# A change to a kernel

A Trainium2 kernel in raw Bass. Each change is traced through the code before it is run; then its result is given, and at the end why.

## The inputs

From the reference program:

~~~python
kernel_name = 'mk_seq_preln_d2_jaxref_r4_0e266a'
~~~

The reference program's inputs, by name, type and shape:

~~~text
L0_attn_x: float32 [1, 4096, 256]
L0_attn_Wk: float32 [64, 256]
L0_attn_Wv: float32 [64, 256]
L0_attn_Wq: float32 [64, 256]
L0_attn_fast_alpha: float32 []
L0_attn_slow_alpha: float32 []
L0_attn_nm_w1: float32 [128, 64]
L0_attn_nm_b1: float32 [128]
L0_attn_nm_w2: float32 [64, 128]
L0_attn_nm_b2: float32 [64]
L0_attn_ir_w1: float32 [64, 256]
L0_attn_ir_b1: float32 [64]
L0_attn_ir_w2: float32 [1, 64]
L0_attn_ir_b2: float32 [1]
L0_attn_pw: float32 [3, 256]
L0_attn_Wo: float32 [256, 64]
L0_attn_norm_w: float32 [64]
L0_ffn_w_router: float32 [256, 8]
L0_ffn_w1: float32 [8, 256, 1024]
L0_ffn_b1: float32 [8, 1024]
L0_ffn_w2: float32 [8, 1024, 256]
L0_ffn_b2: float32 [8, 256]
L1_attn_time_decay: float32 [256]
L1_attn_time_first: float32 [256]
L1_attn_W_tm: float32 [256, 768]
L1_attn_g1: float32 [256]
L1_attn_b1: float32 [256]
L1_attn_tmk: float32 [1, 1, 256]
L1_attn_tmv: float32 [1, 1, 256]
L1_attn_tmr: float32 [1, 1, 256]
L1_attn_W_cm: float32 [256, 1024]
L1_attn_W_cp: float32 [1024, 256]
L1_attn_g2: float32 [256]
L1_attn_b2: float32 [256]
L1_attn_cmk: float32 [1, 1, 256]
L1_attn_cmr: float32 [1, 1, 256]
L1_ffn_w1_w: float32 [1024, 256]
L1_ffn_w1_s: float32 [1024]
L1_ffn_w2_w: float32 [1024, 256]
L1_ffn_w2_s: float32 [1024]
L1_ffn_h1_w: float32 [1024, 1024]
L1_ffn_h1_s: float32 [1024]
L1_ffn_h2_w: float32 [1024, 1024]
L1_ffn_h2_s: float32 [1024]
L1_ffn_w3_w: float32 [256, 1024]
L1_ffn_w3_s: float32 [256]
~~~

## The kernel

This version passes the check below. Parts that the changes do not touch are left out, as marked.

~~~python
import concourse.bass as bass
from concourse import mybir
from contextlib import ExitStack
S, D, DS, HID, NE = 4096, 256, 64, 1024, 8
CH = 128
NC = S // CH
KT = D // 128
BT = 512
NB = S // BT
CPB = BT // CH
PJ = 3 * DS + 3
LOGIT = 0.8472978603872034
# ... lines 13 to 17 left out
        self.eng, self.sem, self.done, self.here, self.at = eng, sem, 0, 0, None
# ... lines 19 to 22 left out
        self.at, self.per, self.here = i, per, 0
# ... lines 24 to 26 left out
        self.at, self.here = None, 0
# ... lines 28 to 35 left out
def build(nc, A):
    fp32, f32r, i32, u32 = mybir.dt.float32, mybir.dt.float32r, mybir.dt.int32, mybir.dt.uint32
    ALU, ACT, AX = mybir.AluOpType, mybir.ActivationFunctionType, mybir.AxisListType
    ds = bass.ds
    ctx = ExitStack()
    with ctx:
# ... lines 42 to 55 left out
        def sb(name, shape, dt=fp32, to=None):
            return (to or ctx).enter_context(nc.sbuf_tensor(name, shape, dt))
# ... lines 58 to 60 left out
        one_m = sb("one_m", [128, 128])
# ... lines 62 to 79 left out
        WP = sb("WP", [128, NC, 256], to=pz)
        pa = ctx.enter_context(ExitStack())
        PR = sb("PR", [128, NC, 200], to=pa)
# ... lines 83 to 85 left out
        ir1T = sb("ir1T", [128, KT, DS], to=pa)
        ir2T = sb("ir2T", [DS, 1], to=pa)
        nm1T = sb("nm1T", [DS, 2 * DS], to=pa)
        nm2T = sb("nm2T", [2 * DS, DS], to=pa)
        wroT = sb("wroT", [128, KT, NE], to=pa)
        woT = sb("woT", [DS, D], to=pa)
        woN = sb("woN", [DS, D], to=pa)
        b_ir1 = sb("b_ir1", [DS, 1], to=pa)
        b_nm1 = sb("b_nm1", [2 * DS, 1], to=pa)
        b_nm2 = sb("b_nm2", [DS, 1], to=pa)
        normw = sb("normw", [DS, 1], to=pa)
        scal = sb("scal", [128, 4], to=pa)
        st = sb("st", [128, NC, 6], to=pa)
        mv = sb("mv", [128, NC, 2], to=pa)
        zt = sb("zt", [128, 2, D], to=pa)
        zT = sb("zT", [128, KT, BT], to=pa)
        vT = sb("vT", [DS, BT], to=pa)
        gT = sb("gT", [DS, BT], to=pa)
        hT = sb("hT", [128, BT], to=pa)
        maskL = sb("maskL", [128, 2, 2, 128], to=pa)
        maskQ = sb("maskQ", [128, 2, 128], to=pa)
        pw_s = sb("pw_s", [128, 2, 132], to=pa)
        lam = sb("lam", [128, 2], to=pa)
        rev = sb("rev", [128, 2], to=pa)
# ... lines 110 to 124 stand in the diff
        nsC = Lv[0:DS, 3072:3073]
        z1T = sb("z1T", [128, 2, KT, 128], to=pa)
        LG = sb("LG", [128, NC, NE], to=pa)
        big = sb("big", [128, NC, DS], to=pa)
        rt = sb("rt", [128, 6, NC, NE], to=pa)
        top8 = sb("top8", [128, NC, 8], to=pa)
        idx8 = sb("idx8", [128, NC, 8], u32, to=pa)
        iota8 = sb("iota8", [128, NC, NE], to=pa)
        base8 = sb("base8", [128, NE], to=pa)
        tri = sb("tri", [128, 128], to=pa)
        cnt8 = sb("cnt8", [128, 4, NE], to=pa)
        ckS = sb("ckS", [128, 1], to=pa)
        ckr = sb("ckr", [128, CK], f32r, to=pa)
        zero = sb("zero", [128, 4 * D], to=pa)
        B = [bank(f"bank{i}") for i in range(8)]
        ld_x, ld_w, ld_s = sem("x_loaded"), sem("weights_loaded"), sem("scalars_loaded")
        consts = sem("constants_ready")
        d_st, p_st = sem("vector_steps"), sem("pool_steps")
        steps = Steps(None, d_st)
        z_rdy, zT_rdy = sem("z_ready"), sem("zT_ready")
        pj_ps, pj_out = sem("projection_in_psum"), sem("projection_taken")
        ti_ps, gT_rdy, vT_rdy = sem("vT_irT_in_psum"), sem("gT_ready"), sem("vT_ready")
        hd_ps, hd_rdy, nu_ps, nu_out = sem("nm_hidden_in_psum"), sem("nm_hidden_ready"), sem("nu_imp_in_psum"), sem("nu_imp_taken")
        sq_rdy, sq_done = sem("sqrt_wanted"), sem("sqrt_done")
        kq_rdy, kqt_ps, kqt_rdy = sem("kq_ready"), sem("kqT_in_psum"), sem("kqT_ready")
        g_ps, l_rdy = sem("gram_in_psum"), sem("L_ready")
        sq_ps, sq_cp = sem("square_in_psum"), sem("square_taken")
        ap_ps, ap_rdy = sem("LX_in_psum"), sem("X_ready")
        yt_ps, yt_rdy = sem("YT_in_psum"), sem("YT_ready")
        w_ps, w_rdy, f_rdy, pp_ps, pp_rdy = (sem("Yf_in_psum"), sem("w_ready"), sem("state_ready"), sem("pred_in_psum"), sem("pred_taken"))
        ub_rdy, ub_ps, ns_rdy, nst_ps, o_rdy, ot_ps, oT_rdy, wo_ps, wo_out = (
            sem("u_copied"), sem("u_rows_in_psum"), sem("ns_ready"), sem("nsT_back_in_psum"), sem("o_ready"),
            sem("oT_in_psum"), sem("oT_ready"), sem("attn_out_in_psum"), sem("x1_ready"))
        z1_rdy, z1_ps, z1T_rdy, lg_ps = (sem("z1_ready"), sem("z1T_in_psum"), sem("z1T_ready"),
                                        sem("logits_in_psum"))
        rk_rdy, rk_ps, scat = sem("mask_ready"), sem("ranks_in_psum"), sem("rows_scattered")
        cp_w = sem("ffn_weights_copied")
        ck_ld, ck_st = [sem(f"check_loaded_{q}") for q in range(2)], sem("check_steps")
        NCK = WORDS // (128 * CK)
        assert NCK % 2 == 0 and WORDS == NCK * 128 * CK
        zf = sem("zeros_stored")
# ... lines 166 to 171 stand in the diff
        block = pblk.enter_context(nc.Block())
        @block.sync
        def _(sp):
            sp.dma_start(x_tok[:, :, :], x_tok_d).then_inc(ld_x, 16)
            col = lambda a: a.rearrange("(p o) -> p o", o=1)
            for dst, src in ((wcat, A["wcatT"]), (wvT, A["wvT"]), (ir1T, A["ir1T"]), (wroT, A["wroT"])):
                sp.dma_start(dst[:, :, :], src.rearrange("(k p) n -> p k n", p=128)).then_inc(ld_w, 16)
            for dst, src in ((ir2T, A["ir2T"]), (nm1T, A["nm1T"]), (nm2T, A["nm2T"]), (woT, A["woT"]),
                             (b_ir1, col(A["ir_b1"])), (b_nm1, col(A["nm_b1"])), (b_nm2, col(A["nm_b2"])),
                             (normw, col(A["norm_w"]))):
                sp.dma_start(dst[:, :], src).then_inc(ld_w, 16)
            for n, a in enumerate((A["fast_alpha"], A["slow_alpha"], A["ir_b2"])):
                sp.dma_start(scal[:, n:n + 1], a.rearrange("(o n) -> o n", o=1).broadcast_to([128, 1])).then_inc(ld_s, 16)
            for n in raw:
                sp.dma_start(raw[n], A["ffn_" + n]).then_inc(cp_w, 16)
            sp.wait_ge(consts, 2)
            for d_ in (z1_d, ym_d):
                v = d_.rearrange("(a p r) d -> a p (r d)", p=128, r=4)
                for a in range(ZF):
                    sp.dma_start(v[a], zero[:, :]).then_inc(zf, 16)
        RSTD, RK, RQ, US, P0, P1, P2, UN, QKD, RO, IMP, T0, T1, T2, T3, RST1 = range(16)
        @block.gpsimd
        def _(pool):
            go = Steps(pool, p_st)
            go(nc.gpsimd.memset(ident[:, :], 0.0))
            nc.gpsimd.memset(one_m[:, :], 1.0)
# ... lines 198 to 215 left out
                pool.dma_start(ckb(q), words[q]).then_inc(ck_ld[q], 16)
            def check(i, q):
                c = i * 2 + q
                k_ = ckb(q)
                pool.wait_ge(ck_ld[q], i * 16 + 16)
                for n, (dst, a, b_, op) in enumerate((
                        (ckr[:, :], k_, one_m[:, 0:1].broadcast_to([128, CK]), ALU.mult),
                        (k_, k_, f32(ckr[:, :]), ALU.subtract),
                        (k_, k_, ckS[:, 0:1].broadcast_to([128, CK]), ALU.mult),
                        (k_, k_, k_, ALU.mult),
                        (lowb[:, :], lowb[:, :], k_, ALU.add))):
                    P.tensor_tensor(dst, a, b_, op).then_inc(ck_st, 1)
                    pool.wait_ge(ck_st, c * 5 + (n + 3))
            def checks(i):
                for q in range(2):
                    check(i, q)
                    pool.dma_start(ckb(q), words[ds(i * 2 + (2 + q), 1)].rearrange("o p n -> (o p) n")).then_inc(ck_ld[q], 16)
            EARLY = 8
            with pool.Fori(0, EARLY) as i:
                checks(i)
            pool.wait_ge(mk_cp, 2)
            with pool.Fori(0, NC // 4) as h:
                for p in range(2):
# ... lines 239 to 246 stand in the diff
            for q in range(2):
                check(NCK // 2 - 1, q)
        @block.vector
        def _(dve):
            V = nc.vector
            go = steps.on(dve)
            def row(t, c):
                return t[:, ds(c, 1), :].rearrange("p o d -> p (o d)")
            def ln_stats():
                for c in range(NC):
                    last = V.bn_stats(st[:, c, :], x_tok[:, c, :])
                go(last)
                for c in range(NC):
                    last = V.bn_aggr(mv[:, c, :], st[:, c, :])
                go(last)
                V.tensor_scalar(small[:, T0, :], mv[:, :, 1], 1e-5, None, ALU.add).then_inc(sq_rdy, 1)
            dve.sem_inc(nu_out, 2)
            dve.sem_inc(pj_out, 2)
            dve.wait_ge(ld_x, 16)
            ln_stats()
            dve.wait_ge(ld_s, 48)
            dve.wait_ge(consts, 2)
            for m in range(2):
                al = scal[:, m:m + 1]
                go(V.tensor_scalar(beta[:, m:m + 1], al, -1.0, 1.0, ALU.mult, ALU.add))
                V.memset(pw_s[:, m, 0:1], 0.0)
                go(V.tensor_tensor_scan(pw_s[:, m, 1:129], al.broadcast_to([128, 128]), ident[:, :], 0.0,
                                        ALU.mult, ALU.add))
                V.tensor_copy(maskQ[:, m, :], pw_s[:, m, 0:128])
                V.tensor_copy(rev[:, m:m + 1], pw_s[:, m, 128:129])
                V.tensor_scalar(maskL[:, m, 1, :], pw_s[:, m, 0:128], beta[:, m:m + 1], None,
                                ALU.mult).then_inc(mk_rdy, 1)
# ... lines 279 to 285 stand in the diff
            dve.wait_ge(ld_w, 16 * 12)
            go(V.tensor_scalar(woN[:, :], woT[:, :], normw[:, :], None, ALU.mult))
            dve.wait_ge(sq_done, 1)
            go(V.reciprocal(small[:, RSTD, :], small[:, T0, :]))
            with dve.Fori(0, NB) as b:
                for j in range(CPB):
                    c = b * CPB + j
                    dve.wait_ge(zt_free, c + 1)
                    V.tensor_scalar(zt[:, j % 2, :], row(x_tok, c), row(mv, c)[:, 0:1],
                                    small[:, RSTD, ds(c, 1)], ALU.subtract, ALU.mult).then_inc(z_rdy, 1)
                dve.wait_ge(ti_ps, b + 1)
                V.tensor_copy(vT[:, :], B[4][0:DS, :]).then_inc(vT_rdy, 1)
                for h in range(2):
                    dve.wait_ge(pj_ps, 2 * b + (h + 1))
                    V.tensor_copy(PR[:, ds(b * CPB + 2 * h, 2), 0:PJ],
                                  B[2 + h][:, 0:400].rearrange("p (j n) -> p j n", j=2)[:, :, 0:PJ]).then_inc(pj_out, 1)
                dve.wait_ge(nu_ps, b + 1)
                V.tensor_scalar(NU[:, ds(b * BT, BT)], B[4][0:DS, :], b_nm2[:, :], None, ALU.add).then_inc(nu_out, 1)
                V.tensor_copy(small[:, IMP, ds(b * CPB, CPB)], B[5][:, 0:CPB]).then_inc(nu_out, 1)
            dve.wait_ge(pj_out, 2 * NB + 2)
            dve.wait_ge(nu_out, 2 * NB + 2)
            go(V.tensor_scalar(small[:, US, :], small[:, IMP, :], scal[:, 2:3], 0.0, ALU.add, ALU.is_gt))
            for dst, o in ((RK, 0), (RQ, 2 * DS)):
                go(V.tensor_tensor(big[:, :, :], PR[:, :, pj(o)], PR[:, :, pj(o)], ALU.mult))
                go(V.tensor_reduce(small[:, dst, :], big[:, :, :], AX.X, ALU.add))
            go(V.tensor_tensor(small[:, T2, :], PR[:, :, PJ - 3], PR[:, :, PJ - 2], ALU.max))
            go(V.tensor_tensor(small[:, T2, :], small[:, T2, :], PR[:, :, PJ - 1], ALU.max))
            for n in range(3):
                last = V.tensor_tensor(small[:, P0 + n, :], PR[:, :, PJ - 3 + n], small[:, T2, :], ALU.subtract)
            last.then_inc(sq_rdy, 1)
            dve.wait_ge(sq_done, 2)
            go(V.tensor_tensor(small[:, T2, :], small[:, P0, :], small[:, P1, :], ALU.add))
            go(V.tensor_tensor(small[:, T2, :], small[:, T2, :], small[:, P2, :], ALU.add))
            go(V.reciprocal(small[:, T3, :], small[:, T2, :]))
            for n in range(3):
                V.tensor_tensor(small[:, P0 + n, :], small[:, P0 + n, :], small[:, T3, :], ALU.mult)
            for dst, o in ((RK, 0), (RQ, 2 * DS)):
                go(V.tensor_scalar(small[:, dst, :], small[:, dst, :], 1e-12, None, ALU.max))
                go(V.reciprocal(small[:, dst, :], small[:, dst, :]))
                go(V.tensor_tensor(PR[:, :, pj(o)], PR[:, :, pj(o)],
                                   small[:, dst, :].rearrange("p (c o) -> p c o", o=1).broadcast_to([128, NC, DS]), ALU.mult))
            go(V.tensor_tensor(big[:, :, :], PR[:, :, pj(0)], PR[:, :, pj(2 * DS)], ALU.mult))
            go(V.tensor_reduce(small[:, QKD, :], big[:, :, :], AX.X, ALU.add))
            go(V.memset(state[:, :, :], 0.0))
            dve.sem_inc(oT_rdy, 1)
            dve.sem_inc(f_rdy, 1)
            dve.sem_inc(pp_rdy, 1)
            def prepare(t, p, j):
# ... lines 334 to 340 stand in the diff
                pr, u = row(PR, c), small[:, US, ds(c, 1)]
# ... lines 342 to 350 stand in the diff
                for m in range(2):
                    gm = B[4 + j][:, m * 128:(m + 1) * 128].rearrange("p (o n) -> p o n", o=1)
                    V.tensor_tensor(L[:, p, j, 0, 2 * m:2 * m + 2, :], gm.broadcast_to([128, 2, 128]),
                                    maskL[:, m, :, :], ALU.mult)
                qk = B[4 + j][:, 256:384].rearrange("p (o n) -> p o n", o=1)
                V.tensor_tensor(QM[:, p, j, :, :], qk.broadcast_to([128, 2, 128]), maskQ[:, :, :],
                                ALU.mult).then_inc(l_rdy, 1)
            def apply(t, p, n):
                for j in range(2):
# ... lines 360 to 379 stand in the diff
            def turn(t, p, head=True, tail=True):
                apply(t, p, 0)
                if head:
                    prepare(t + 1, 1 - p, 0)
                apply(t, p, 1)
                if tail:
                    rows_w(t - 1, 1 - p, 0)
                if head:
                    prepare(t + 1, 1 - p, 1)
                apply(t, p, 2)
                if tail:
                    new_state(t - 1, 0)
                if head:
                    right_side(t + 1, 1 - p, 0)
                apply(t, p, 3)
                if tail:
                    rows_w(t - 1, 1 - p, 1)
                apply(t, p, 4)
                if tail:
                    new_state(t - 1, 1)
                if head:
                    right_side(t + 1, 1 - p, 1)
                apply(t, p, 5)
# ... lines 403 to 421 left out
            dve.wait_ge(w_rdy, NC)
            dve.wait_ge(pp_rdy, NC + 1)
            go(V.tensor_tensor(big[:, :, :], WP[:, :, 128:128 + DS], WP[:, :, 128 + DS:256], ALU.add))
            go(V.scalar_tensor_tensor(big[:, :, :], big[:, :, :], -0.5, PR[:, :, pj(DS)], ALU.mult, ALU.add))
            go(V.tensor_tensor(big[:, :, :], big[:, :, :], big[:, :, :], ALU.mult))
            go(V.tensor_reduce(small[:, UN, :], big[:, :, :], AX.X, ALU.add))
# ... lines 428 to 435 left out
            def gate_rows(b):
                V.tensor_copy(cv(ubc), small[:, UN, ds(b * CPB, CPB)].rearrange("p (c o) -> p c o", o=1)
                              .broadcast_to([128, CPB, DS])).then_inc(ub_rdy, 1)
            def neuron(b):
                dve.wait_ge(ub_ps, b + 1)
                V.tensor_scalar(aN, B[0][0:DS, :], -1.0, 1.0, ALU.mult, ALU.add)
                go(V.tensor_tensor(bN, B[0][0:DS, :], NU[:, ds(b * BT, BT)], ALU.mult))
# ... lines 443 to 445 left out
            def per_token(s_, b):
                return small[:, s_, ds(b * CPB, CPB)].rearrange("p (c o) -> p c o", o=1).broadcast_to([128, CPB, DS])
            def output(b, neurons, gates):
# ... lines 449 to 455 left out
                for s_, o in ((T0, 128), (T1, 0), (T2, 128 + DS), (T3, DS)):
                    go(V.tensor_tensor(cv(ts), WP[:, ds(b * CPB, CPB), o:o + DS], per_token(s_, b), ALU.mult))
                    go(V.tensor_tensor(ot, ot, ts, ALU.add))
                go(V.tensor_tensor(ts, ot, ot, ALU.mult))
                V.tensor_reduce(small[:, RO, ds(b * CPB, CPB)], cv(ts), AX.X, ALU.add).then_inc(o_rdy, 1)
# ... lines 461 to 474 left out
            for c in range(NC):
                last = V.scalar_tensor_tensor(x_tok[:, c, :], WP[:, c, :], small[:, RO, c:c + 1], x_tok[:, c, :],
# ... lines 477 to 481 left out
            with dve.Fori(0, NC // 4) as t:
                for j in range(4):
                    c = t * 4 + j
                    z_ = (row(x_tok, c), row(mv, c)[:, 0:1], small[:, RST1, ds(c, 1)], ALU.subtract, ALU.mult)
                    dve.wait_ge(z1_ps, c + 1)
                    V.tensor_scalar(zt[:, j % 2, :], *z_).then_inc(z1_rdy, 1)
                    V.tensor_scalar(row(WP, c), *z_)
            dve.wait_ge(lg_ps, NC)
            go(V.tensor_copy(LG[:, :, :], B[2][:, 0:NC * NE].rearrange("p (c e) -> p c e", e=NE)))
            bc = lambda a: a.rearrange("p (c o) -> p c o", o=1).broadcast_to([128, NC, NE])
            for n, (src, m_, oh) in enumerate(((LG[:, :, :], T1, 0), (rt[:, 2, :, :], T2, 1))):
                go(V.tensor_reduce(small[:, m_, :], src, AX.X, ALU.max))
                go(V.tensor_tensor(rt[:, 3, :, :], src, bc(small[:, m_, :]), ALU.is_equal))
                go(V.scalar_tensor_tensor(rt[:, 3, :, :], rt[:, 3, :, :], -64.0, iota8[:, :, :], ALU.mult, ALU.add))
                go(V.tensor_reduce(small[:, T3, :], rt[:, 3, :, :], AX.X, ALU.min))
# ... lines 497 to 503 left out
            go(V.tensor_reduce(small[:, T3, :], LG[:, :, :], AX.X, ALU.add))
# ... lines 505 to 508 left out
            for e in range(NE):
                last = V.tensor_tensor_scan(rt[:, 2, :, e], one_m[:, 0:NC], rt[:, 4, :, e], 0.0, ALU.mult, ALU.add)
# ... lines 511 to 516 left out
            go(V.tensor_tensor_scan(cnt8[:, 2, :], one_m[:, 0:NE], cnt8[:, 3, :], 0.0, ALU.mult, ALU.add))
# ... lines 518 to 521 left out
            go(V.tensor_tensor(rt[:, 4, :, :], rt[:, 4, :, :],
                               base8[:, :].rearrange("p (o e) -> p o e", o=1).broadcast_to([128, NC, NE]), ALU.add))
            for oh, dst in ((0, slot1), (1, slot2)):
                go(V.tensor_tensor(rt[:, 5, :, :], rt[:, 4, :, :], rt[:, oh, :, :], ALU.mult))
                go(V.tensor_reduce(small[:, T3, :], rt[:, 5, :, :], AX.X, ALU.add))
                go(V.tensor_copy(dst[:, :], small[:, T3, :]))
            V.memset(tiles0[:, 0:1], 0)
            V.tensor_copy(tiles0[0:1, 1:NE + 1], cnt8[0:1, 2, :])
        @block.scalar
        def _(act):
            A_ = nc.scalar
            act.sem_inc(wo_out, 1)
            act.wait_ge(sq_rdy, 1)
            A_.activation(small[:, T0, :], small[:, T0, :], ACT.Sqrt).then_inc(sq_done, 1)
            act.wait_ge(ld_w, 16 * 12)
            with act.Fori(0, NB) as b:
                act.wait_ge(zt_free, b * CPB + (CPB + 2))
                for k in range(KT):
                    A_.activation(zT[:, k, :], B[k][:, :], ACT.Copy).then_inc(zT_rdy, 1)
                act.wait_ge(ti_ps, b + 1)
                A_.activation(gT[:, :], B[5][0:DS, :], ACT.Gelu, bias=b_ir1[:, :]).then_inc(gT_rdy, 1)
                act.wait_ge(hd_ps, b + 1)
                A_.activation(hT[:, :], B[6][:, :], ACT.Gelu, bias=b_nm1[:, :]).then_inc(hd_rdy, 1)
            act.wait_ge(sq_rdy, 2)
            A_.activation(small[:, RK, :], small[:, RK, :], ACT.Sqrt)
            A_.activation(small[:, RQ, :], small[:, RQ, :], ACT.Sqrt)
# ... lines 548 to 554 stand in the diff
                    act.wait_ge(sq_ps, t * (2 * LEVELS - 2) + (2 * n + j + 1))
                    src = B[j][:, :].rearrange("p (a n) -> p a n", a=4)
                    if n < LEVELS - 2:
                        A_.activation(L[:, p, j, (n + 1) % 2, :, :], src, ACT.Copy).then_inc(sq_cp, 1)
                    else:
# ... lines 560 to 566 stand in the diff
                if tail:
                    yt(t - 1)
                for n in range(1, LEVELS - 1):
                    square(t, p, n)
                    if n in (2, 4) and head:
                        transposed(t + 1, 1 - p, n // 2 - 1)
            for j in range(2):
                transposed(0, 0, j)
            turn(0, 0, tail=False)
            with act.Fori(0, NC // 4 - 1) as h:
                turn(h * 2 + 1, 1)
                turn(h * 2 + 2, 0)
            turn(NC // 2 - 1, 1, head=False)
            yt(NC // 2 - 1)
            with act.Fori(0, NB) as b:
                act.wait_ge(ot_ps, b + 1)
                A_.activation(oT, B[2][0:DS, :], ACT.Copy).then_inc(oT_rdy, 1)
                act.wait_ge(wo_ps, b + 1)
                for h in range(2):
                    last = A_.activation(WP[:, ds(b * CPB + 2 * h, 2), :], B[3 + h][:, :].rearrange("p (c d) -> p c d", c=2),
                                         ACT.Copy)
                last.then_inc(wo_out, 1)
            for n in (3, 4):
                act.wait_ge(sq_rdy, n)
                s_ = RO if n == 3 else T0
                A_.activation(small[:, s_, :], small[:, s_, :], ACT.Sqrt).then_inc(sq_done, 1)
            with act.Fori(0, NC // 4) as t:
                for j in range(4):
                    act.wait_ge(z1_ps, t * 4 + (j + 3))
                    A_.activation(z1T[:, j % 2, :, :], B[j % 2][:, 0:256].rearrange("p (k n) -> p k n", k=2),
                                  ACT.Copy).then_inc(z1T_rdy, 1)
            act.wait_ge(sq_rdy, 5)
            A_.activation(small[:, T2, :], small[:, T2, :], ACT.Exp)
            A_.activation(LG[:, :, :], LG[:, :, :], ACT.Exp).then_inc(sq_done, 1)
        @block.tensor
        def _(pe):
            T = nc.tensor
            I_ = ident[:, :]
            pe.sem_inc(zt_free, 2)
            pe.wait_ge(mk_rdy, 2)
# ... lines 607 to 613 stand in the diff
            with pe.Fori(0, NB) as b:
                for j in range(CPB):
                    pe.wait_ge(z_rdy, b * CPB + (j + 1))
                    for k in range(KT):
                        last = T.transpose(B[k][:, j * CH:(j + 1) * CH], zt[:, j % 2, k * 128:(k + 1) * 128], I_)
                    last.then_inc(zt_free, 1)
                pe.wait_ge(zT_rdy, b * 2 + 2)
                pe.wait_ge(nu_out, b * 2 + 2)
                for w, o in ((wvT, 4), (ir1T, 5)):
                    for k in range(KT):
                        last = T.matmul(B[o][0:DS, :], w[:, k, :], zT[:, k, :], start=(k == 0), stop=(k == KT - 1))
                last.then_inc(ti_ps, 1)
                for h in range(2):
                    pe.wait_ge(pj_out, b * 2 + (h + 1))
                    for jj in range(2):
                        j = 2 * h + jj
                        for k in range(KT):
                            last = T.matmul(B[2 + h][:, jj * 200:jj * 200 + PJ], zT[:, k, j * CH:(j + 1) * CH],
                                            wcat[:, k, :], start=(k == 0), stop=(k == KT - 1))
                    last.then_inc(pj_ps, 1)
                pe.wait_ge(vT_rdy, b + 1)
                T.matmul(B[6][:, :], nm1T[:, :], vT[:, :], start=True, stop=True).then_inc(hd_ps, 1)
                pe.wait_ge(gT_rdy, b + 1)
                for j in range(CPB):
                    T.matmul(B[5][:, j:j + 1], gT[:, j * CH:(j + 1) * CH], ir2T[:, :], start=True, stop=True)
                pe.wait_ge(hd_rdy, b + 1)
                T.matmul(B[4][0:DS, :], nm2T[:, :], hT[:, :], start=True, stop=True).then_inc(nu_ps, 1)
# ... lines 641 to 654 stand in the diff
                    if n == 0:
                        pe.wait_ge(l_rdy, t * 2 + (j + 3))
                        pe.wait_ge(x_rdy, t * 2 + (j + 1))
                    else:
                        pe.wait_ge(sq_cp, t * (2 * LEVELS - 2) + (2 * (n - 1) + j + 1))
                    Ln = L[:, p, j, n % 2, :, :]
                    if n < LEVELS - 1:
                        for m in range(2):
                            a, b_ = Ln[:, 2 * m, :], Ln[:, 2 * m + 1, :]
                            if n < LEVELS - 2:
                                T.matmul(B[j][:, 256 * m:256 * m + 128], b_, a, start=True, stop=True)
                            last = T.matmul(B[j][:, 256 * m + 128:256 * m + 256], a, b_, start=True, stop=True)
                        last.then_inc(sq_ps, 1)
                    if n > 0:
                        pe.wait_ge(ap_rdy, t * (2 * LEVELS) + (2 * (n - 1) + j + 1))
# ... lines 670 to 707 stand in the diff
                    if tail:
                        if n == 0:
                            y_transposes(t - 1, 1 - p)
                        elif n == 1:
                            y_state(t - 1, 0)
                        elif n == 2:
                            predict(t - 1, 1 - p, 0)
                        elif n == 3:
                            y_state(t - 1, 1)
                        elif n == 4:
                            predict(t - 1, 1 - p, 1)
                    if head:
                        if n in (2, 4):
                            transposes(t + 1, 1 - p, n // 2 - 1)
                        if n in (4, 5):
                            grams(t + 1, 1 - p, n - 4)
            pe.sem_inc(l_rdy, 2)
            for j in range(2):
                transposes(0, 0, j)
            for j in range(2):
                grams(0, 0, j)
            turn(0, 0, tail=False)
            with pe.Fori(0, NC // 4 - 1) as h:
                turn(h * 2 + 1, 1)
# ... lines 732 to 737 left out
            def gate_columns(b):
                pe.wait_ge(ub_rdy, b + 1)
                for j in range(CPB):
                    last = T.matmul(B[0][0:DS, j * CH:(j + 1) * CH], ubc[:, j * DS:(j + 1) * DS], I_, start=True, stop=True)
# ... lines 742 to 748 left out
            def output(b):
                pe.wait_ge(o_rdy, b + 1)
                for j in range(CPB):
                    last = T.matmul(B[2][0:DS, j * CH:(j + 1) * CH], ot[:, j * DS:(j + 1) * DS], I_, start=True, stop=True)
# ... lines 753 to 769 left out
            def z1_columns(c, j):
                pe.wait_ge(z1_rdy, c + 1)
                for k in range(KT):
                    last = T.transpose(B[j % 2][:, k * 128:(k + 1) * 128], zt[:, j % 2, k * 128:(k + 1) * 128], I_)
                last.then_inc(z1_ps, 1)
            def logits(c, j):
                pe.wait_ge(z1T_rdy, c + 1)
                for k in range(KT):
                    last = T.matmul(B[2][:, ds(c * NE, NE)], z1T[:, j % 2, k, :], wroT[:, k, :], start=(k == 0), stop=(k == KT - 1))
# ... lines 779 to 791 left out
            T.matmul(B[1][:, 0:NC * NE], one_m[:, :], rt[:, 3, :, :].rearrange("p c e -> p (c e)"),
# ... lines 793 to 821 left out
        def expert_tiles(eng, before, body, after):
            with eng.Fori(0, NE // 2) as p:
                for q in range(2):
                    e = p * 2 + q
                    t0 = eng.value_load(tiles0[0:1, ds(e, 1)], min_val=0, max_val=MT)
                    t1 = eng.value_load(tiles0[0:1, ds(e + 1, 1)], min_val=1, max_val=MT)
# ... lines 828 to 835 left out
        def _(sp):
            sp.dma_start(b1s[:, :], A["b1T"]).then_inc(eb_ld, 16)
            for e in range(NE):
                sp.dma_start(b2s[:, e, :], A["b2"][e:e + 1, :].broadcast_to([128, D])).then_inc(eb_ld, 16)
            def weights(e):
                sp.wait_ge(ew_free, e + 1)
                sp.dma_start(st1[:, :, :], w1_d[ds(e, 1)].rearrange("o p k n -> p (o k) n")).then_inc(ew_ld, 16)
                sp.dma_start(st2[:, :, :], w2_d[ds(e, 1)].rearrange("o p k n -> p (o k) n")).then_inc(ew_ld, 16)
            def rows(e, q, t):
                sp.wait_ge(xg_free, t + 1)
                sp.wait_ge(scat, 16 * 2 * NC)
                sp.dma_start(xg[:, :, :], z1_d[ds(t * TT, TT), :].rearrange("(j p) d -> p j d", p=128))\
# ... lines 848 to 853 left out
        def _(pool):
            go = Steps(pool, p_st2)
            pool.wait_ge(zf, 16 * 2 * ZF)
            for c in range(NC):
                for s_ in (slot1, slot2):
                    pool.indirect_dma_start(z1_d, bass.IndirectOffsetOnAxis(s_[:, c:c + 1].bitcast(u32), 0),
                                            WP[:, c, :], None).then_inc(scat, 16)
# ... lines 861 to 874 left out
        def _(pe):
# ... lines 876 to 887 left out
            def tile(e, q, t):
                pe.wait_ge(ew_rdy, e + 1)
                pe.wait_ge(xT_rdy, t + 1)
                for m in range(KH):
                    pe.wait_ge(h_act, t * KH + (m + 1))
                    for k in range(KT):
                        ms = slice(m * 128, (m + 1) * 128)
# ... lines 895 to 899 left out
                for k in range(KH):
                    if k % 2 == 0:
                        pe.wait_ge(h_rdy, t * 4 + (k // 2 + 1 + 4))
                    for j in range(2):
                        js = slice(j * 128, (j + 1) * 128)
# ... lines 905 to 912 left out
        def _(act):
            act.sem_inc(h_act, 4)
            act.wait_ge(eb_ld, 16 * (NE + 1))
            def tile(e, q, t):
                for m in range(KH):
# ... lines 918 to 920 left out
                    nc.scalar.activation(h32[:, m, :], B[m % 4][:, 0:TT], ACT.Gelu_apprx_tanh,
                                         bias=b1s[:, ds(e * KH + m, 1)]).then_inc(h_act, 1)
                act.wait_ge(y_rdy, t * 2 + 4)
                act.dma_start(ym_d[ds(t * TT, TT), :].rearrange("(j p) d -> p j d", p=128),
# ... lines 925 to 930 left out
        def _(dve):
# ... lines 932 to 952 left out
            def tile(e, q, t):
# ... lines 954 to 961 left out
                for j in range(2):
                    dve.wait_ge(dn_ps, t * 2 + (j + 1))
                    V.tensor_tensor(yt[:, j, :], B[5 + j][:, 0:D], b2s[:, ds(e, 1), :].rearrange("p o d -> p (o d)"),
# ... lines 965 to 1014 left out
        def _(sp):
            for n, v in enumerate(("time_decay", "time_first", "tmk", "tmv", "tmr", "g1", "b1v", "g2", "b2v", "cmk", "cmr")):
                sp.dma_start(vec[:, n, :], A[v]).then_inc(v_ld, 16)
            sp.dma_start(wst[:, :, :], byk(A["W_tm"])).then_inc(wt_ld, 16)
            with sp.Fori(0, NB) as b:
                sp.wait_ge(xa_rdy, b + 1)
                sp.dma_start(byk(xa_d)[:, :, ds(b * BT, BT)], tmp[:, 2, :, :]).then_inc(xa_out, 16)
                sp.dma_start(byk(sx_d)[:, :, ds(b * BT, BT)], tmp[:, 3, :, :]).then_inc(xa_out, 16)
            sp.wait_ge(xa_out, 32 * NB + 32)
        @block.gpsimd
        def _(pool):
# ... lines 1026 to 1030 left out
            def scaled(g, gate, c):
                P.tensor_tensor(g[:, c % NG, :], g[:, c % NG, :], gate[:, c:c + 1].broadcast_to([128, D]),
# ... lines 1033 to 1047 left out
            for n, w in enumerate((wcm, wcp)):
# ... lines 1049 to 1058 left out
        def _(dve):
# ... lines 1060 to 1072 left out
            def statistics(n):
                c0, c1 = batches[n], batches[n + 1]
                cs = slice(c0, c1)
# ... lines 1076 to 1097 left out
            def tokens(b):
                for j in range(CPB):
                    c = b * CPB + j
                    x_, m_ = x_tok[:, ds(c, 1), :].rearrange("p o d -> p (o d)"), mv3[:, ds(c, 1), 0:1].rearrange("p o s -> p (o s)")
                    dve.wait_ge(tk_free, c + 1)
                    V.tensor_scalar(tk[:, j % 2, 1, :], x_, m_, small[:, 1, ds(c, 1)], ALU.subtract, ALU.mult)
                    V.tensor_scalar(tk[:, j % 2, 2, :], x_, m_, small[:, 3, ds(c, 1)], ALU.subtract,
# ... lines 1105 to 1109 left out
            def products(b, p):
                dve.wait_ge(pv2_rdy, b + 1)
                for i, m_ in enumerate((TMK, TMV, TMR)):
# ... lines 1113 to 1117 left out
            def wkv(b, p, more=True):
# ... lines 1119 to 1121 left out
                for k in range(KT):
                    last = V.tensor_tensor_scan(stt_[:, MX, k, 1:BT + 1], vec[:, W_, k:k + 1].broadcast_to([128, BT]),
# ... lines 1124 to 1184 left out
        def _(act):
# ... lines 1186 to 1188 left out
            def statistics(n):
                cs = slice(batches[n], batches[n + 1])
# ... lines 1191 to 1193 left out
            def blocks_T(b, p, first=False):
# ... lines 1195 to 1208 left out
                for i, q_ in enumerate((QMK, QMV, QMR)):
# ... lines 1210 to 1212 left out
            def copies(b):
                for j in range(CPB):
                    c = b * CPB + j
                    act.wait_ge(tk_free, c + 1)
                    A_.activation(tk[:, j % 2, 0, :], x_tok[:, ds(c, 1), :].rearrange("p o d -> p (o d)"),
# ... lines 1218 to 1221 left out
            def wkv(b, p, more=True):
# ... lines 1223 to 1230 left out
                A_.activation(pq[:, :, :], stt_[:, SM, :, 1:BT + 1], ACT.Ln, bias=epsv[:, 0:1]).then_inc(ex_d, 1)
# ... lines 1232 to 1239 left out
                A_.activation(den[:, :, :], den[:, :, :], ACT.Ln, bias=epsv[:, 0:1]).then_inc(dn_l, 1)
# ... lines 1241 to 1313 left out
        def _(sp):
            xa, sx, x3 = byk(xa_d), byk(sx_d), byk(x3_d)
            def load(b, q, first=False):
                sp.dma_start(IN[:, q, 0, :, :], xa[:, :, ds(b * BT, BT)]).then_inc(cin_ld[q], 16)
# ... lines 1318 to 1321 left out
                else:
                    sp.dma_start(IN[:, q, 1, :, :], xa[:, :, ds(b * BT - 1, BT)]).then_inc(cin_ld[q], 16)
            def load_sum(b, q):
                sp.dma_start(IN[:, q, 2, :, :], sx[:, :, ds(b * BT, BT)]).then_inc(csx_ld[q], 16)
# ... lines 1326 to 1329 left out
            def store(t, q):
                b = t * 2 + q
                sp.wait_ge(x3_rdy, b + 1)
                sp.dma_start(x3[:, :, ds(b * BT, BT)], x3b[:, q, :, :]).then_inc(x3_out[q], 16)
# ... lines 1334 to 1344 left out
        def _(dve):
            V = nc.vector
            go = steps.on(dve)
            one = lambda a: a.rearrange("p (o n) -> p o n", o=1).broadcast_to([128, KT, BT])
# ... lines 1349 to 1413 left out
        def _(pool):
            def parts(b, q, loaded):
                pool.wait_ge(cin_ld[q], loaded)
                pool.wait_ge(kk_tk, b * KH + 4)
                wide = lambda n: vec[:, n, :].rearrange("p (k o) -> p k o", o=1).broadcast_to([128, KT, BT])
# ... lines 1419 to 1528 left out
        def _(sp):
# ... lines 1530 to 1536 left out
            def store(b):
                sp.wait_ge(o_rdy2, b + 1)
                sp.dma_start(byk(A["out"])[:, :, ds(b * BT, BT)], outb[:, :, :]).then_inc(o_out, 16)
            with sp.Fori(0, NB // 2 - 1) as t:
                for q in range(2):
                    b = t * 2 + q
                    store(b)
                    sp.dma_start(x3i[:, q, :, :], x3[:, :, ds((b + 2) * BT, BT)]).then_inc(x3_ld[q], 16)
# ... lines 1545 to 1548 left out
        def _(dve):
# ... lines 1550 to 1553 left out
            V.tensor_reduce(flg[:, :], lowb[:, :], AX.X, ALU.add).then_inc(low_bits, 1)
            dve.wait_ge(low_bits, 2)
            V.tensor_scalar(flr[0:1, 0:1], B[7][0:1, 0:1], 0.0, None, ALU.is_gt).then_inc(low_bits, 1)
            one = lambda a: a.rearrange("p (o n) -> p o n", o=1).broadcast_to([128, KT, BT])
# ... lines 1558 to 1570 left out
            def turn(t, following):
                for q in range(2):
                    b = t * 2 + q
                    x_ = x3i[:, q, :, :]
# ... lines 1575 to 1596 left out
                    for k in range(KT):
                        last = V.scalar_tensor_tensor(outb[:, k, :], B[6 + k][:, :],
                                                      scl[:, off["w3"] + k:off["w3"] + k + 1], x_[:, k, :],
# ... lines 1600 to 1649 left out
        def _(pe):
            T = nc.tensor
            pe.wait_ge(low_bits, 1)
            T.matmul(B[7][:, 0:1], one_m[:, :], flg[:, :], start=True, stop=True).then_inc(low_bits, 1)
# ... lines 1654 to 1667 left out
            def block_of(b, q, exact, more):
# ... lines 1669 to 1677 left out
                for m in range(KH):
                    pe.wait_ge(bk_free, b * (3 * KH) + (m + 3))
                    for n, nm in enumerate(("w1", "w2")):
# ... lines 1681 to 1759 left out
~~~

## The check

Each version is built for the chip and then run in the instruction-level simulator with its race detector on. The run must end, and the outputs must be finite and agree with the reference within bounds. A version can fail by a data race, a semaphore race, a deadlock, NaN or inf, wrong values, a read of memory that it has not written, or a refusal by the build. The simulator fills memory that was never written with NaN and refuses most reads of bytes that still belong to an earlier tile.

## Change 1, to the kernel above

~~~diff
--- before.py
+++ after.py
@@ -110,15 +110,15 @@
         beta = sb("beta", [128, 2], to=pa)
         blam = sb("blam", [128, 2], to=pa)
         alC = sb("alC", [128, 2], to=pa)
-        state = sb("state", [DS, 2, DS], to=pa)
-        KQ = sb("KQ", [128, 2, 2, 3, DS], to=pa)
+        state = sb("state", [128, 2, DS], to=pa)
+        KQ = sb("KQ", [128, 2, 2, 4, DS], to=pa)
         KR = sb("KR", [128, 2, 2, 2, DS], to=pa)
-        KQT = sb("KQT", [DS, 2, 2, 5, 128], to=pa)
-        X = sb("X", [128, 2, 2, 2, 128], to=pa)
+        KQT = sb("KQT", [128, 2, 2, 3, 128], to=pa)
+        X = sb("X", [128, 2, 2, 2, 2, DS], to=pa)
         L = sb("L", [128, 2, 2, 2, 4, 128], to=pa)
         QM = sb("QM", [128, 2, 2, 2, 128], to=pa)
-        YT = sb("YT", [DS, 2, 2, 128], to=pa)
-        lamr = sb("lamr", [DS, 2, 128], to=pa)
+        YT = sb("YT", [128, 2, 128], to=pa)
+        lamr = sb("lamr", [128, 128], to=pa)
         Lv = L[:, :, :, :, :, :].rearrange("p a b c d e -> p (a b c d e)")
         ubc, ot, ts = Lv[:, 0:CPB * DS], Lv[:, 256:256 + CPB * DS], Lv[:, 512:512 + CPB * DS]
         aN, bN, nsT, oT = (Lv[0:DS, 1024 + n * BT:1024 + (n + 1) * BT] for n in range(4))
@@ -166,6 +166,7 @@
         ZF = MT * TT // (128 * 4)
         x_rdy, lq_rdy, mk_cp = sem("right_side_ready"), sem("decayed_q_ready"), sem("decay_rows_ready")
         zt_free, mk_rdy, mk_ps = sem("z_buffer_free"), sem("masks_ready"), sem("mask_transposes_in_psum")
+        half = [slice(m * DS, (m + 1) * DS) for m in range(2)]
         def pj(o, n=1):
             return slice(o, o + n * DS)
         pblk = ctx.enter_context(ExitStack())
@@ -239,8 +240,8 @@
                     for j in range(2):
                         c = h * 4 + (2 * p + j)
                         pool.wait_ge(kqt_rdy, c + 1)
-                        nc.gpsimd.tensor_tensor(KQT[:, p, j, 3:5, :], KQT[:, p, j, 2:3, :].broadcast_to([DS, 2, 128]),
-                                                lamr[:, :, :], ALU.mult).then_inc(lq_rdy, 1)
+                        nc.gpsimd.tensor_tensor(KQT[:, p, j, 2, :], KQT[:, p, j, 1, :], lamr[:, :],
+                                                ALU.mult).then_inc(lq_rdy, 1)
                     checks(h * 2 + (EARLY + p))
             with pool.Fori(NC // 2 + EARLY, NCK // 2 - 1) as i:
                 checks(i)
@@ -279,7 +280,7 @@
             dve.wait_ge(mk_ps, 1)
             for m in range(2):
                 V.tensor_copy(maskL[:, m, 0, :], B[0][:, m * 128:(m + 1) * 128])
-                V.tensor_copy(lamr[:, m, :], B[1][0:DS, 128 * (m + 1):128 * (m + 2)]).then_inc(mk_cp, 1)
+                V.tensor_copy(lamr[half[m], :], B[1][half[m], 128 * (m + 1):128 * (m + 2)]).then_inc(mk_cp, 1)
                 go(V.tensor_copy(lam[:, m:m + 1], B[1][:, m:m + 1]))
                 V.tensor_scalar(alC[:, m:m + 1], B[1][:, 2 + m:3 + m], scal[:, m:m + 1], None, ALU.mult)
                 go(V.tensor_tensor(blam[:, m:m + 1], beta[:, m:m + 1], lam[:, m:m + 1], ALU.mult))
@@ -334,7 +335,7 @@
                 c = t * 2 + j
                 pr, u = row(PR, c), small[:, US, ds(c, 1)]
                 V.tensor_copy(KQ[:, p, j, 0, :], pr[:, pj(0)])
-                V.tensor_copy(KQ[:, p, j, 2, :], pr[:, pj(2 * DS)])
+                V.tensor_copy(KQ[:, p, j, 2:4, :], pr[:, pj(2 * DS)].rearrange("p (o d) -> p o d", o=1).broadcast_to([128, 2, DS]))
                 V.tensor_scalar(KQ[:, p, j, 1, :], pr[:, pj(0)], u, None, ALU.mult).then_inc(kq_rdy, 1)
             def right_side(t, p, j):
                 c = t * 2 + j
@@ -342,9 +343,9 @@
                 dve.wait_ge(kq_rdy, c + 1)
                 for m in range(2):
                     V.tensor_scalar(KR[:, p, j, m, :], KQ[:, p, j, m, :], rev[:, m:m + 1], None, ALU.mult)
-                    V.tensor_scalar(X[:, p, j, m, DS:2 * DS], KQ[:, p, j, m, :], blam[:, m:m + 1], None, ALU.mult)
-                V.tensor_scalar(X[:, p, j, 0, 0:DS], pr[:, pj(DS)], beta[:, 0:1], None, ALU.mult)
-                V.tensor_scalar(X[:, p, j, 1, 0:DS], pr[:, pj(DS)], beta[:, 1:2], u, ALU.mult, ALU.mult).then_inc(x_rdy, 1)
+                    V.tensor_scalar(X[:, p, j, 1, m, :], KQ[:, p, j, m, :], blam[:, m:m + 1], None, ALU.mult)
+                V.tensor_scalar(X[:, p, j, 0, 0, :], pr[:, pj(DS)], beta[:, 0:1], None, ALU.mult)
+                V.tensor_scalar(X[:, p, j, 0, 1, :], pr[:, pj(DS)], beta[:, 1:2], u, ALU.mult, ALU.mult).then_inc(x_rdy, 1)
             def masks(t, p, j):
                 c = t * 2 + j
                 dve.wait_ge(g_ps, c + 1)
@@ -360,20 +361,20 @@
                     dve.wait_ge(ap_ps, t * (2 * LEVELS) + (2 * n + j + 1))
                     if n == 0:
                         dve.wait_ge(x_rdy, t * 2 + (j + 1))
-                    V.tensor_tensor(X[:, p, j, :, :], X[:, p, j, :, :],
-                                    B[2 + j][:, 0:256].rearrange("p (m n) -> p m n", m=2),
+                    x_ = X[:, p, j, :, :, :].rearrange("p a m d -> p (a m d)")
+                    V.tensor_tensor(x_, x_, B[2 + j][:, 0:256],
                                     ALU.subtract if n == 0 else ALU.add).then_inc(ap_rdy, 1)
             def rows_w(t, p, j):
                 c = t * 2 + j
                 dve.wait_ge(w_ps, c + 1)
-                V.tensor_tensor(row(WP, c)[:, 0:128].rearrange("p (m n) -> p m n", m=2), X[:, p, j, :, 0:DS],
+                V.tensor_tensor(row(WP, c)[:, 0:128].rearrange("p (m n) -> p m n", m=2), X[:, p, j, 0, :, :],
                                 B[6][:, 0:128].rearrange("p (m n) -> p m n", m=2), ALU.subtract).then_inc(w_rdy, 1)
             def new_state(t, j):
                 c = t * 2 + j
                 dve.wait_ge(pp_ps, c + 1)
                 for m in range(2):
-                    last = V.scalar_tensor_tensor(state[:, m, :], state[:, m, :], alC[0:DS, m:m + 1],
-                                                  B[6][0:DS, 256 + m * DS:256 + (m + 1) * DS], ALU.mult, ALU.add)
+                    last = V.scalar_tensor_tensor(state[half[m], m, :], state[half[m], m, :], alC[half[m], m:m + 1],
+                                                  B[6][half[m], 256 + m * DS:256 + (m + 1) * DS], ALU.mult, ALU.add)
                 last.then_inc(f_rdy, 1)
                 V.tensor_copy(row(WP, c)[:, 128:256], B[7][:, 0:128]).then_inc(pp_rdy, 1)
                 dve.wait_ge(f_rdy, c + 2)
@@ -548,7 +549,7 @@
             A_.activation(small[:, P0:P0 + 3, :], small[:, P0:P0 + 3, :], ACT.Exp).then_inc(sq_done, 1)
             def transposed(t, p, j):
                 act.wait_ge(kqt_ps, t * 2 + (j + 1))
-                A_.activation(KQT[:, p, j, 0:3, :], B[4 + j][0:DS, 0:384].rearrange("p (a n) -> p a n", a=3),
+                A_.activation(KQT[:, p, j, 0:2, :], B[4 + j][:, 0:256].rearrange("p (a n) -> p a n", a=2),
                               ACT.Copy).then_inc(kqt_rdy, 1)
             def square(t, p, n):
                 for j in range(2):
@@ -560,7 +561,7 @@
                         A_.activation(L[:, p, j, (n + 1) % 2, 1::2, :], src[:, 1::2, :], ACT.Copy).then_inc(sq_cp, 1)
             def yt(t):
                 act.wait_ge(yt_ps, t + 1)
-                A_.activation(YT[:, :, :, :], B[7][0:DS, :].rearrange("p (j m n) -> p j m n", j=2, m=2),
+                A_.activation(YT[:, :, :], B[7][:, 0:256].rearrange("p (j n) -> p j n", j=2),
                               ACT.Copy).then_inc(yt_rdy, 1)
             def turn(t, p, head=True, tail=True):
                 square(t, p, 0)
@@ -607,7 +608,7 @@
             for m in range(2):
                 T.transpose(B[0][:, m * 128:(m + 1) * 128], maskL[:, m, 1, :], I_)
                 T.matmul(B[1][:, m:m + 1], pw_s[0:1, m, 1:129], one_m[0:1, 0:1], start=True, stop=True)
-                T.matmul(B[1][0:DS, 128 * (m + 1):128 * (m + 2)], one_m[0:1, 0:DS], pw_s[0:1, m, 1:129], start=True, stop=True)
+                T.matmul(B[1][:, 128 * (m + 1):128 * (m + 2)], one_m[0:1, :], pw_s[0:1, m, 1:129], start=True, stop=True)
                 last = T.matmul(B[1][:, 2 + m:3 + m], one_m[0:1, :], pw_s[0:1, m, 128:129], start=True, stop=True)
             last.then_inc(mk_ps, 1)
             pe.wait_ge(ld_w, 16 * 12)
@@ -641,14 +642,15 @@
             def transposes(t, p, j):
                 pe.wait_ge(kq_rdy, t * 2 + (j + 1))
                 pe.wait_ge(l_rdy, t * 2 + (j + 1))
-                for a in range(3):
-                    last = T.matmul(B[4 + j][0:DS, a * 128:(a + 1) * 128], KQ[:, p, j, a, :], I_, start=True, stop=True)
+                for a in range(2):
+                    last = T.transpose(B[4 + j][:, a * 128:(a + 1) * 128],
+                                       KQ[:, p, j, 2 * a:2 * a + 2, :].rearrange("p a d -> p (a d)"), I_)
                 last.then_inc(kqt_ps, 1)
             def grams(t, p, j):
                 pe.wait_ge(kqt_rdy, t * 2 + (j + 1))
-                for n, (a, b_) in enumerate(((0, 0), (1, 1), (0, 2))):
-                    last = T.matmul(B[4 + j][:, n * 128:(n + 1) * 128], KQT[:, p, j, a, :], KQT[:, p, j, b_, :],
-                                    start=True, stop=True)
+                for n, (h, a) in enumerate(((0, 0), (1, 0), (0, 1))):
+                    last = T.matmul(B[4 + j][:, n * 128:(n + 1) * 128], KQT[half[h], p, j, 0, :],
+                                    KQT[half[h], p, j, a, :], start=True, stop=True)
                 last.then_inc(g_ps, 1)
             def level(t, p, n, first):
                 for j in range(2):
@@ -670,38 +672,32 @@
                     elif not first:
                         pe.wait_ge(ap_rdy, t * (2 * LEVELS))
                     for m in range(2):
-                        last = T.matmul(B[2 + j][:, m * 128:(m + 1) * 128], Ln[:, 2 * m + 1, :], X[:, p, j, m, :],
-                                        start=True, stop=True)
+                        last = T.matmul(B[2 + j][:, 0:256].rearrange("p (a m d) -> p a m d", a=2, m=2)[:, :, m, :],
+                                        Ln[:, 2 * m + 1, :], X[:, p, j, :, m, :], start=True, stop=True)
                     last.then_inc(ap_ps, 1)
             def y_transposes(t, p):
                 pe.wait_ge(ap_rdy, (t + 1) * (2 * LEVELS))
                 pe.wait_ge(pp_rdy, t * 2 + 1)
                 for j in range(2):
-                    for m in range(2):
-                        last = T.matmul(B[7][0:DS, (2 * j + m) * 128:(2 * j + m + 1) * 128], X[:, p, j, m, DS:2 * DS], I_,
-                                        start=True, stop=True)
+                    last = T.transpose(B[7][:, j * 128:(j + 1) * 128], X[:, p, j, 1, :, :].rearrange("p m d -> p (m d)"), I_)
                 last.then_inc(yt_ps, 1)
+            both = state[:, :, :].rearrange("p m d -> p (m d)")
             def y_state(t, j):
                 c = t * 2 + j
                 pe.wait_ge(yt_rdy, t + 1)
                 pe.wait_ge(f_rdy, c + 1)
-                for m in range(2):
-                    last = T.matmul(B[6][:, m * DS:(m + 1) * DS], YT[:, j, m, :], state[:, m, :], start=True, stop=True)
-                last.then_inc(w_ps, 1)
+                T.matmul(B[6][:, 0:128], YT[:, j, :], both, start=True, stop=True).then_inc(w_ps, 1)
             def predict(t, p, j):
                 c = t * 2 + j
                 pe.wait_ge(pp_rdy, c + 1)
                 pe.wait_ge(lq_rdy, c + 1)
+                T.matmul(B[7][:, 0:128], KQT[:, p, j, 2, :], both, start=True, stop=False)
+                pe.wait_ge(w_rdy, c + 1)
+                w = WP[:, ds(c, 1), 0:2 * DS].rearrange("p o d -> p (o d)")
                 for m in range(2):
-                    T.matmul(B[7][:, m * DS:(m + 1) * DS], KQT[:, p, j, 3 + m, :], state[:, m, :],
-                             start=True, stop=False)
-                    if m == 0:
-                        pe.wait_ge(w_rdy, c + 1)
-                    w = WP[:, ds(c, 1), m * DS:(m + 1) * DS].rearrange("p o d -> p (o d)")
-                    T.matmul(B[7][:, m * DS:(m + 1) * DS], QM[:, p, j, m, :], w, start=False, stop=True)
-                    last = T.matmul(B[6][0:DS, 256 + m * DS:256 + (m + 1) * DS], KR[:, p, j, m, :], w,
-                                    start=True, stop=True)
-                last.then_inc(pp_ps, 1)
+                    T.matmul(B[7][:, m * DS:(m + 1) * DS], QM[:, p, j, m, :], w[:, half[m]], start=False, stop=True)
+                T.matmul(B[6][:, 256:384], KR[:, p, j, :, :].rearrange("p m d -> p (m d)"), w,
+                         start=True, stop=True).then_inc(pp_ps, 1)
             def turn(t, p, head=True, tail=True):
                 for n in range(LEVELS):
                     level(t, p, n, not tail)
~~~

### Trace

1. The hunks, in the diff's order.
 - Buffers: `state` goes to [128,2,64], `KQ` to 4 planes, `KQT` to [128,2,2,3,128], `X` to [128,2,2,a,m,64], `YT` to [128,2,128], `lamr` to [128,128].
 - `half` names partitions 0:64 and 64:128.
 - Pool: one multiply writes `KQT[...,2,:]`, with one `lq_rdy`.
 - DVE set-up: `lamr[half[m]]` from bank 1, with `mk_cp`.
 - DVE `prepare`: `KQ` 2:4 gets q twice. `right_side`, `apply` and `rows_w` use the new `X` order. `new_state` works on `half[m]`.
 - ACT: `transposed` copies [128,256] of bank 4+j, and `yt` copies bank 7 columns 0:256.
 - PE: lamr matmul on 128 rows, two transposes, grams on `half[h]`, strided level output in bank 2+j, block-diagonal `y_state` and `predict`.

2. Space. Per partition, `KQ` grows from 3072 to 4096 bytes, `KQT` shrinks from 10240 to 6144, `YT` from 2048 to 1024 and `lamr` from 1024 to 512. `state` and `X` keep 512 and 4096 bytes. The sum falls.

3. `lamr`. `T.matmul(B[1][:, 128 * (m + 1):128 * (m + 2)], one_m[0:1, :], ...)` fills all 128 partitions, columns 128:256 for m=0 and 256:384 for m=1. DVE takes partitions 0:64 of the first and 64:128 of the second, so every row of `lamr` is written. Two `mk_cp` increments match `pool.wait_ge(mk_cp, 2)`.

4. Are the off-diagonal blocks of `both` ever unwritten? `go(V.memset(state[:, :, :], 0.0))` covers the enlarged tensor. `new_state` writes only `state[half[m], m, :]`, so the other blocks stay 0. `y_state` then gives YT_m times state_m in columns 64m, the old result.

5. `KQ` and `KQT`. Transpose a=0 takes planes 0,1 (k and uk) and puts kT on partitions 0:64 and ukT on 64:128. Transpose a=1 puts qT on both halves. Output and input are fp32, 128 by 128. ACT copies both blocks after `kqt_ps`. Grams (0,0), (1,0), (0,1) form kk, (uk)(uk) and kq in columns 0:128, 128:256 and 256:384, as `masks` reads them.

6. Slot reuse of `KQT[...,2,:]`. In turn t at n=2, PE issues `predict(t - 1, 1 - p, 0)` and then `transposes(t + 1, 1 - p, 0)`. ACT and Pool follow through `kqt_ps` and `kqt_rdy`, so Pool's overwrite comes after the read. Matmuls complete in program order, as the Trainium skill states on its TensorE matmul page. At n=4 the same holds for j=1.

7. `X` layout. The level's output element (a,d) for m lands at column 128a+64m+d, and `x_` flattens (a m d) to the same index. Values are a=0 and k-parts a=1, as `rows_w` and `y_transposes` expect. The moving operand is [128,2,64] and the output [128,2,64]: 128 columns in one bank. Each is `start=True, stop=True`, so clearing bits loses nothing.

8. `predict`. The first matmul writes B[7] 0:128 with start; the two `QM` matmuls use `start=False` on 0:64 and 64:128. `w_rdy` is waited before `w` is read. `KR` as [128,128] against `w` gives four blocks in B[6] 256:384, and `new_state` reads only the diagonal ones at `B[6][half[m], 256 + m * DS:...]`. `alC` comes from a 128-row matmul, so its partitions 64:128 exist. One `pp_ps` per chunk, as before.

9. Banks 6 and 7 between engines. The write to B[6] 256:384 follows `w_rdy`, after DVE's read of columns 0:128. `y_state` for the next chunk waits `f_rdy` c+1, after `new_state` read B[6]. `predict` waits `pp_rdy` c+1, and the earlier `yt_rdy` wait in `y_state` covers ACT's read of B[7].

10. `KR` and `X` overwrites. In `turn`, `new_state(t - 1, 0)` waits `pp_ps` before `right_side(t + 1, 1 - p, 0)`, so PE has finished with slot 1-p. This closes for j=1 with `new_state(t - 1, 1)`.

11. Do the new grams share a bank between row tiles? For c=0, j=0: n=0 reads `KQT[half[0], 0, 0, 0, :]`, contracting over partitions 0:64. n=1 reads `KQT[half[1], ...]`, partitions 64:128. n=2 returns to 0:64. All three write B[4], partitions 0:127. The only wait is `pe.wait_ge(kqt_rdy, ...)` before the loop; nothing stands between the matmuls, and only the last carries `g_ps`. Before the change all three operands started at partition 0, so no second row tile existed.

12. What does that mean? The row tile follows the operands' start partition, so n=0 is at row 0 and n=1 at row 64. The Trainium skill's TensorE page says matmuls on distinct row groups run concurrently, starting about 4 ns apart. Its PSUM page says different row tiles may not access one bank at the same time, that software must synchronise them, and that such writes to one bank and quadrant raise a collision although the columns are disjoint. Completion in order does not stop the overlap. With 128 columns each, n=0 and n=1 overlap in B[4], then n=1 and n=2, and again for every chunk in B[4] or B[5].

13. Are there other mixed row tiles? The lamr set-up uses K=1 at partition 0 only, and the remaining new matmuls contract over all 128 partitions. The fault is confined to `grams`.

14. Weighing. Layouts, counts, initial values and handshakes close. The riskiest new access is the gram on `KQT[half[1], ...]` into the bank that its neighbours on `half[0]` write; no line orders them. It is met at `grams(0, 0, 0)`, before any output. The forecast is a PSUM bank conflict between row tiles. The doubt is whether the detector models concurrency inside one TensorE queue.

Verdict before the run: it fails with a data race (chance of passing: 50 in 100).

### Result

The version failed with a data race.

~~~text
PsumBankConflict: PSUM bank conflict (core 0): PE WRITE(bank4) and the earlier PE WRITE(bank4) both use PSUM bank 4, partitions 0-31, and nothing orders them: the earlier instruction is PE instruction #221 and engine PE is only synchronized with PE instructions through #218. PSUM collision: two Tensor Engine matmuls from different row tiles (stationary operands at SBUF partitions 0 and 64, tiling mode 64x128) write the same PSUM bank quadrant (partitions 0-127 and 0-127) without ordering. The PE array runs different row tiles of one tiling mode concurrently; on trn2 this is NRT error 1004 (PSUM_COLLISION) at 4 or more fp32 columns per matmul and silently wrong sums at 1-2 columns.
Prior Instruction I-2246 :  PE Matmult wait:S[kqT_ready]>=1 out=[dt.float32@bank4_set:[[512, 128], [1, 128]]] in=[dt.float32@KQT_set:[[1536, 64], [1, 128]], dt.float32@KQT_set:[[1536, 64], [1, 128]]] start_tensor_calc=True stop_tensor_calc=True tile_size=(64, 128) tile_position=(0, 0) 
Current Instruction I-2247 :  PE Matmult out=[dt.float32@bank4_set+128:[[512, 128], [1, 128]]] in=[dt.float32@KQT_set+98304:[[1536, 64], [1, 128]], dt.float32@KQT_set+98304:[[1536, 64], [1, 128]]] start_tensor_calc=True stop_tensor_calc=True tile_size=(64, 128) tile_position=(64, 0) 
~~~

## Why change 1 failed

Another version passed the same check. Against the failing version (the hunks that bear on the fault; 2 others are left out):

~~~diff
--- before.py
+++ after.py
@@ -113,7 +113,7 @@
         state = sb("state", [128, 2, DS], to=pa)
         KQ = sb("KQ", [128, 2, 2, 4, DS], to=pa)
         KR = sb("KR", [128, 2, 2, 2, DS], to=pa)
-        KQT = sb("KQT", [128, 2, 2, 3, 128], to=pa)
+        KQT = sb("KQT", [128, 2, 2, 4, 128], to=pa)
         X = sb("X", [128, 2, 2, 2, 2, DS], to=pa)
         L = sb("L", [128, 2, 2, 2, 4, 128], to=pa)
         QM = sb("QM", [128, 2, 2, 2, 128], to=pa)
@@ -549,7 +549,7 @@
             A_.activation(small[:, P0:P0 + 3, :], small[:, P0:P0 + 3, :], ACT.Exp).then_inc(sq_done, 1)
             def transposed(t, p, j):
                 act.wait_ge(kqt_ps, t * 2 + (j + 1))
-                A_.activation(KQT[:, p, j, 0:2, :], B[4 + j][:, 0:256].rearrange("p (a n) -> p a n", a=2),
+                A_.activation(KQT[:, p, j, 0:3, :], B[4 + j][:, 0:384].rearrange("p (a n) -> p a n", a=3),
                               ACT.Copy).then_inc(kqt_rdy, 1)
             def square(t, p, n):
                 for j in range(2):
@@ -642,15 +642,15 @@
             def transposes(t, p, j):
                 pe.wait_ge(kq_rdy, t * 2 + (j + 1))
                 pe.wait_ge(l_rdy, t * 2 + (j + 1))
-                for a in range(2):
-                    last = T.transpose(B[4 + j][:, a * 128:(a + 1) * 128],
-                                       KQ[:, p, j, 2 * a:2 * a + 2, :].rearrange("p a d -> p (a d)"), I_)
+                kq_ = KQ[:, p, j, :, :].rearrange("p a d -> p (a d)")
+                for a in range(3):
+                    last = T.transpose(B[4 + j][:, a * 128:(a + 1) * 128], kq_[:, a * DS:a * DS + 128], I_)
                 last.then_inc(kqt_ps, 1)
             def grams(t, p, j):
                 pe.wait_ge(kqt_rdy, t * 2 + (j + 1))
-                for n, (h, a) in enumerate(((0, 0), (1, 0), (0, 1))):
-                    last = T.matmul(B[4 + j][:, n * 128:(n + 1) * 128], KQT[half[h], p, j, 0, :],
-                                    KQT[half[h], p, j, a, :], start=True, stop=True)
+                for n, (a, b_) in enumerate(((0, 0), (1, 1), (0, 2))):
+                    last = T.matmul(B[4 + j][:, n * 128:(n + 1) * 128], KQT[0:DS, p, j, a, :], KQT[0:DS, p, j, b_, :],
+                                    start=True, stop=True)
                 last.then_inc(g_ps, 1)
             def level(t, p, n, first):
                 for j in range(2):
~~~

The cause is in `grams`. Its loop `((0, 0), (1, 0), (0, 1))` takes both operands from `KQT[half[h], p, j, ...]`, so the first matmul contracts over partitions 0:64 and the second over 64:128, and both write bank 4, partitions 0-127. The operands' start partition sets the row tile: the message prints `tile_position=(0, 0)` for I-2246 and `(64, 0)` for I-2247, each with `tile_size=(64, 128)`. Only I-2246 carries the `kqT_ready` wait; nothing stands between the two. Their columns differ (`bank4_set` against `+128`), but a collision goes by bank and quadrant.

The deciding rule is in the Trainium skill's PSUM page and the message alike: different row tiles of one tiling mode must not write one bank and quadrant at once, and software must order them.

The repair takes three transposes over windows `kq_[:, a * DS:a * DS + 128]`, which put k, uk and q on partitions 0:64 of three planes. `KQT` gains a plane, ACT copies three, and `grams` reads only `KQT[0:DS, ...]`, one row tile. That cures it. The original kernel was protected the same way, by a 64-partition `KQT` starting at 0.

A chip would be harmed: the PSUM page records error 1004 at 4 or more fp32 columns, and these write 128.

The trace in hindsight. The forecast was right. Steps 11 and 12 decided it: operands at partitions 0 and 64, one bank, no wait between them. The message names that very pair, the first two matmuls of `grams` in bank 4. Step 2's byte counts recompute: 3072 to 4096, 10240 to 6144, 2048 to 1024, 1024 to 512. The result settles step 14's doubt: the detector does model row tiles running concurrently inside one TensorE queue. Step 12's second overlap, n=1 with n=2, and the later chunks were not run, since the check stopped at the first pair. The passing version keeps the strided level output and block-diagonal `state` of steps 4 and 7, so those closings stand in the simulator.

To carry over. When a change packs two operands onto partition halves and contracts over each half, check whether consecutive matmuls from different start partitions write the same PSUM bank and quadrant without a wait between them; disjoint columns and in-order completion do not make that safe.
